# A change to a kernel

A Trainium2 kernel in raw Bass. Each change is traced through the code before it is run; then its result is given, and at the end why.

## The inputs

From the reference program:

~~~python
kernel_name = 'mk_perceiver_d1_seqx_r4_e1e522'
~~~

The reference program's inputs, by name, type and shape:

~~~text
x: float32 [64, 64, 256]
ctx_768: float32 [64, 256, 192]
L0_xattn_Wv: float32 [128, 256]
L0_xattn_bv: float32 [128]
L0_xattn_Wt: float32 [128, 192]
L0_xattn_bt: float32 [128]
L0_attn_wq: float32 [256, 256]
L0_attn_bq: float32 [256]
L0_attn_wk: float32 [256, 256]
L0_attn_bk: float32 [256]
L0_attn_wv: float32 [256, 256]
L0_attn_bv: float32 [256]
L0_attn_wo: float32 [256, 256]
L0_attn_bo: float32 [256]
L0_ffn_router_w: float32 [256, 14]
L0_ffn_w1: float32 [14, 256, 512]
L0_ffn_b1: float32 [14, 512]
L0_ffn_w2: float32 [14, 512, 256]
L0_ffn_b2: float32 [14, 256]
~~~

## The kernel

This version passes the check below. Parts that the changes do not touch are left out, as marked.

~~~python
from contextlib import ExitStack
import numpy as np
import concourse.bass as bass
from concourse import mybir
F32 = mybir.dt.float32
BF16 = mybir.dt.bfloat16
U32 = mybir.dt.uint32
I32 = mybir.dt.int32
ALU = mybir.AluOpType
ACT = mybir.ActivationFunctionType
AX = mybir.AxisListType
P = 128
B, S, D = 64, 64, 256
SC, DC, H = 256, 192, 128
NH, HD = 16, 16
E, F = 14, 512
NTOK = B * S
NT = NTOK // P
CK = DC // 2
KC = D // P
FC = F // P
# ... lines 22 to 24 left out
HG = RG // HD
VW = 2 * (HD + 1)
EW = KC * F + FC * D
NSLOT = NTOK // P + E - 1
EVEN = -(-(NTOK // P + E // 2) // 4) * 4
REGION = NTOK + P
PAD0 = 8
REC = 264
R_RSTD, R_MEAN, R_VAR, R_PROB, R_TOK = D, D + 1, D + 2, D + 3, D + 4
NOWHERE = 1 << 20
# ... lines 35 to 41 stand in the diff
            return
        if most is not None:
            value = min(value, most)
    engine.wait_ge(semaphore, value)
def run_steps(engine, step, first, last, lo=LO, hi=HI, turn=TURN):
    for i in range(first, lo):
        step(i, i % turn)
    with engine.Fori(0, (hi - lo) // turn) as n:
        for k in range(turn):
            step(n * turn + (lo + k), (lo + k) % turn)
    for i in range(hi, last):
        step(i, i % turn)
def live(t):
    return not isinstance(t, int) or 0 <= t < NT
# ... lines 56 to 61 left out
def within(t, part):
    return not isinstance(t, int) or part[0] <= t < part[1]
def arrivals(t, slot, ring, each):
# ... lines 65 to 71 stand in the diff
        def sb(name, shape, dtype=F32):
            return ctx.enter_context(nc.sbuf_tensor(name, shape, dtype))
        def sem(name):
            return ctx.enter_context(nc.semaphore(name))
        W = sb("W", [P, E * EW])
# ... lines 77 to 79 left out
        early = W[:, 3 * EW:3 * EW + 18 * P]
# ... lines 81 to 84 left out
        def rows(t):
            return tok[:, bass.ds(t * D, D)]
        wv_s = sb("wv_s", [P, KC, H])
# ... lines 88 to 96 stand in the diff
        bk_s = sb("bk_s", [P, KC])
        bv_s = sb("bv_s", [P, D])
# ... lines 99 to 101 left out
        ones = sb("ones", [P, P])
        ones16 = sb("ones16", [P, P], BF16)
        before16 = sb("before16", [P, P], BF16)
        mhalf = sb("mhalf", [P, 1])
        eps = sb("eps", [P, 1])
        zero_u = sb("zero_u", [P, 1], U32)
        token_of = sb("token_of", [P, 4, 1], U32)
        iota_e = sb("iota_e", [P, E])
        token_ids = sb("token_ids", [P, NT], U32)
        slot_no = sb("slot_no", [P, 1])
        slot_off = sb("slot_off", [P, 1])
        region0 = sb("region0", [P, E])
# ... lines 114 to 128 left out
        xnT = sb("xnT", [P, 2, D])
        stats = sb("stats", [P, 2, 6])
        mv = sb("mv", [P, 2, 2])
        vareps = sb("vareps", [P, 2, 1])
        rstd = sb("rstd", [P, 2, 1])
# ... lines 134 to 137 left out
        vv = sb("vv", [P, D])
        vvsum = sb("vvsum", [P, NH])
# ... lines 140 to 144 left out
        dot = sb("dot", [P, NH])
        coef = sb("coef", [P, NH])
        along = sb("along", [P, D])
# ... lines 148 to 170 stand in the diff
        origin = sb("origin", [NSLOT, E + 1])
        rise = sb("rise", [NSLOT, E])
# ... lines 173 to 179 left out
        psum = ctx.enter_context(nc.psum_tensor("psum", [P, 8 * 512], F32))
        def bank(n, width=512):
            return psum[:, n * 512:n * 512 + width]
        x_in = [sem(f"x_in{n}") for n in range(4)]
# ... lines 184 to 190 stand in the diff
            first_made
            a_consts_in consts_in zeroed consts_made vd_ones weights_in b2_in pads_out
            a_stats_raw a_stats a_vareps a_rstd a_xn a_xT_psum a_xT t_psum t_sbuf v_psum v_sbuf
            vnorm_psum vnorm_sbuf norms_psum dots_psum norms_sbuf norms_inv cos_sbuf tok_sum
# ... lines 195 to 202 stand in the diff
        s = {n: sem(n) for n in names}
# ... lines 204 to 211 stand in the diff
                    for to, source in rest:
                        sp.dma_start(to, source).then_inc(s["consts_in"], 16)
                need(sp, x_in[k], arrivals(i - 4, k, 4, 16))
                sp.dma_start(rows(i), x[bass.ds(i * P, P), :]).then_inc(x_in[k], 16)
# ... lines 216 to 254 left out
            sp.wait_ge(s["x3_ok"], NT)
            load_expert(E - 1)
# ... lines 257 to 264 stand in the diff
                at = sp.value_load(base_tab[0:1, bass.ds(i, 1)], min_val=0, max_val=E * REGION)
                sp.dma_start(slot_rec[:, k, :], routed[bass.ds(at, P), :]).then_inc(rec_in[k], 16)
                if isinstance(i, int) and i == part[1] - 1:
                    for t in range(i - 3, i + 1):
                        sp.wait_ge(y_out[t % 4], arrivals(t, t % 4, 4, 16))
            run_slots(sp, load_slot, 0, 0, used_tab)
        @block.gpsimd
        def _(pool):
# ... lines 273 to 277 left out
            def later_consts(i):
                if i < 4:
                    pool.memset(arena[:, i * 1024:(i + 1) * 1024], 0.0).then_inc(s["zeroed"], 1)
                elif i < 6:
                    half = 2 * NPAIR * VW
                    pool.memset(arena[:, 8192 + (i - 4) * half:8192 + (i - 3) * half], 0.0).then_inc(s["zeroed"], 1)
                    pool.memset((rec, pad_rec)[i - 4][:], 0.0).then_inc(s["zeroed"], 1)
                elif i == 6:
# ... lines 286 to 288 left out
                    pool.affine_select(out=before16[:, :], in_=before16[:, :], compare_op=ALU.is_gt, fill=0.0, base=0,
# ... lines 290 to 296 stand in the diff
                    pool.wait_ge(s["zeroed"], ZEROED)
                    pool.iota(pad_rec[:, R_TOK:R_TOK + 1].bitcast(U32), [[0, 1]], base=NOWHERE, channel_multiplier=0)\
                        .then_inc(s["consts_made"], 1)
            def context_step(i, k):
                t, p = i + 2, k % 2
                if live(t):
                    need(pool, s["a_stats"], t + 1)
                    pool.tensor_tensor(vareps[:, p], mv[:, p, 1:2], eps[:, :], ALU.add).then_inc(s["a_vareps"], 1)
                    need(pool, s["a_vareps"], t + 1)
                    need(pool, s["a_xn"], t - 1)
                    pool.tensor_tensor(rstd[:, p], vareps[:, p], mhalf[:, :], ALU.pow).then_inc(s["a_rstd"], 1)
                u, q = i - 2, k % 2
                if live(u):
                    need(pool, s["cos_sbuf"], u + 1)
                    pool.tensor_tensor(rows(u), rows(u), cos[:, q, :], ALU.add).then_inc(s["tok_sum"], 1)
# ... lines 312 to 332 stand in the diff
                if live(i):
                    need(pool, s["xn_ok"], i + 1)
                    pool.tensor_tensor(rows(i), rows(i), bo_s[:, :], ALU.add).then_inc(s["bo_added"], 1)
                if live(y):
                    need(pool, s["coef_ok"], y + 1)
                    v_y = v_s[:, (k - 3) % 4, :].rearrange("p (h d) -> p h d", h=NH)
                    pool.tensor_tensor(along[:, :].rearrange("p (h d) -> p h d", h=NH), v_y,
# ... lines 340 to 346 stand in the diff
                    need(pool, s["val_ok"], i + 1)
                    need(pool, s["vvsum_raw"], i)
                    pool.tensor_tensor(vv[:, :], v_s[:, k % 4, :], v_s[:, k % 4, :], ALU.mult).then_inc(s["vv_ok"], 1)
                if live(n):
                    p = k % 2
                    need(pool, s["stats_ok"], n + 1)
                    pool.tensor_tensor(vareps[:, p], mv[:, p, 1:2], eps[:, :], ALU.add).then_inc(s["vareps_ok"], 1)
# ... lines 354 to 359 stand in the diff
            context_step(NT - 1, 3)
            pool.wait_ge(s["a_xn"], NT)
# ... lines 362 to 370 stand in the diff
                    need(pool, s["g_y"], i + 1)
                    need(pool, s["g_token"], i + 1)
                if within(t, part):
# ... lines 374 to 376 left out
                    pool.tensor_tensor(token_of[:, r, :], slot_rec[:, r, R_TOK:R_TOK + 1].bitcast(U32), zero_u[:, :],
                                       ALU.add).then_inc(s["g_token"], 1)
# ... lines 379 to 385 left out
        def _(dve):
# ... lines 387 to 394 left out
            def context_step(i, k):
# ... lines 396 to 409 left out
                if live(u):
                    need(dve, s["norms_sbuf"], u + 1)
                    dve.reciprocal(rnorm[:, q, :], norm[:, q, :]).then_inc(s["norms_inv"], 1)
# ... lines 413 to 415 left out
                    dve.scalar_tensor_tensor(cos[:, q, :], rnorm[:, q, :], 1.0 / COS_EPS, bank(6 + q, SC),
                                             ALU.min, ALU.mult).then_inc(s["cos_sbuf"], 1)
                if isinstance(i, int) and i == HI:
# ... lines 419 to 538 stand in the diff
                    dve.tensor_tensor(prob[:, (k - 1) % 2, :].rearrange("p (h j) -> p h j", h=NH), s_ps,
                                      smax[:, :].unsqueeze(2).broadcast_to([P, NH, S]), ALU.subtract)\
# ... lines 541 to 547 left out
            attention_step(-1, 3)
# ... lines 549 to 557 stand in the diff
                instruction.then_inc(s["plan"], 1)
            def settle():
                dve.wait_ge(s["plan"], done[0])
# ... lines 561 to 627 left out
        def _(act):
# ... lines 629 to 632 left out
            def context_step(i, k):
# ... lines 634 to 643 left out
                if live(t):
                    need(act, s["t_psum"], t + 1)
                    act.activation(tT[:, p, :], bank(2 + p), ACT.Identity, bias=xbt_s[:, 0:1])
                    act.activation(tsq[:, p, :], bank(2 + p), ACT.Square, bias=xbt_s[:, 0:1]).then_inc(s["t_sbuf"], 1)
# ... lines 648 to 651 left out
                if live(t):
                    need(act, s["vnorm_psum"], t + 1)
# ... lines 654 to 666 stand in the diff
                        need(act, kd_in[p], arrivals(i - 2, p, 2, 64))
                    for c in range(KC):
# ... lines 669 to 678 stand in the diff
                    act.activation(probT[:, p, :], psum[:, 1024:2048], ACT.Copy).then_inc(s["pT_ok"], 1)
# ... lines 680 to 685 left out
                if live(y):
# ... lines 687 to 689 left out
                    act.activation(oT[:, q, :], bank(5, D), ACT.Copy).then_inc(s["oT_ok"], 1)
                if live(i):
                    need(act, s["k_ok"], i + 1)
                    for h in range(0, HC, 2):
                        r = slice(h * HD, (h + 1) * HD)
# ... lines 695 to 700 stand in the diff
                    act.activation(xnT[:, 1 - p, :], bank(5, D), ACT.Copy).then_inc(s["xT_ok"], 1)
                if live(u):
                    q = (k - 1) % 2
                    need(act, s["centred"], u + 1)
                    act.activation(prob[:, q, :], prob[:, q, :], ACT.Exp, scale=HD ** -0.5).then_inc(s["exp_ok"], 1)
                if live(u):
# ... lines 707 to 713 left out
                    act.activation(vd[0:S, q, 1, :, 0:HD], heads(v_swap[0:S, q, :], 0), ACT.Copy)
                    act.activation(vd[S:P, q, 1, :, HD + 1:VW - 1], heads(v_s[S:P, r, :], 1), ACT.Copy)\
# ... lines 716 to 722 stand in the diff
            act.wait_ge(s["plan_ok"], 3)
# ... lines 724 to 741 left out
        def _(pe):
            pe.wait_ge(s["a_consts_in"], 64)
            pe.wait_ge(s["first_made"], 5)
            def turn(tile, source, signal):
                for c in range(KC):
                    mm = pe.transpose(tile[:, c * P:(c + 1) * P], source[:, c * P:(c + 1) * P], ident[:, :])
                mm.then_inc(signal, 1)
            def context_step(i, k):
# ... lines 750 to 766 left out
                if live(u):
# ... lines 768 to 770 left out
                    for b in range(2):
                        h = slice(b * S, (b + 1) * S)
                        mm = pe.matmul(bank(4 + q, SC)[h, :], vnorm[:, q, h], tsq[:, q, b * SC:(b + 1) * SC],
# ... lines 774 to 776 left out
                    for b in range(2):
                        h = slice(b * S, (b + 1) * S)
                        mm = pe.matmul(bank(6 + q, SC)[h, :], vT[:, q, h], tT[:, q, b * SC:(b + 1) * SC],
                                       start=True, stop=True)
                    mm.then_inc(s["dots_psum"], 1)
                if live(t):
                    need(pe, s["a_xT"], n + 1, NT)
                    need(pe, s["v_sbuf"], t + 1)
# ... lines 785 to 795 stand in the diff
                        h = slice(b * S, (b + 1) * S)
                        for g in range(2):
                            r = slice(g * RG, (g + 1) * RG)
                            mm = pe.matmul(bank(g)[h, c * HG * S:(c + 1) * HG * S],
# ... lines 800 to 802 left out
                def before_scores():
                    if live(u):
                        q = (k - 1) % 2
                        need(pe, kd_in[q], arrivals(u, q, 2, 64))
# ... lines 807 to 823 stand in the diff
                    for m, weight in enumerate((wk_s, wq_s)):
                        for c in range(KC):
                            at = (m * KC + c) * P
                            for d in range(KC):
# ... lines 828 to 833 stand in the diff
                    for n in range(NPAIR):
                        mm = pe.transpose(psum[:, 1024 + n * P:1024 + (n + 1) * P], prob[:, p, n * P:(n + 1) * P],
# ... lines 836 to 882 stand in the diff
                            mm = pe.matmul(bank(7)[h, n * VW:(n + 1) * VW], probT[:, p, n * P + b * S:n * P + (b + 1) * S],
                                           vd[:, p, b, n, :], start=True, stop=True)
# ... lines 885 to 911 stand in the diff
                mm = pe.transpose(bank(0)[0:1, n * P:n * P + NSLOT], column[:, :], ident[0:NSLOT, 0:NSLOT])
            mm.then_inc(s["rows_psum"], 1)
            pe.wait_ge(s["plan_ok"], 3)
            pe.wait_ge(s["weights_in"], 16 * (HI - LO + 4))
            def expert_step(i, k, part):
                t, p, u, q = i + 1, k % 2, i - 1, (k - 1) % 2
                if within(i, part):
# ... lines 919 to 921 left out
                    for c in range(KC):
                        mm = pe.matmul(bank(p), xgT[:, p, c * P:(c + 1) * P], W[:, bass.ds(e * EW + c * F, F)],
# ... lines 924 to 945 left out
def rows_first(a, parts):
    n = a.shape[0] // parts
    return np.ascontiguousarray(a.reshape(parts, n, a.shape[1]).transpose(1, 0, 2))
def columns(a):
    return np.ascontiguousarray(a.reshape(-1, P).T)
def in_order(a):
    n = a.reshape(KC, 2, HG, HD, -1).transpose(1, 0, 2, 3, 4)
    return np.ascontiguousarray(n.reshape(a.shape))
def lay_out(x, ctx_768, L0_xattn_Wv, L0_xattn_bv, L0_xattn_Wt, L0_xattn_bt, L0_attn_wq, L0_attn_bq, L0_attn_wk,
# ... lines 955 to 958 left out
    return {
# ... lines 960 to 968 left out
        "woT": rows_first(in_order(L0_attn_wo.T), KC),
        "bq": columns(L0_attn_bq),
# ... lines 971 to 976 stand in the diff
        "b2": np.ascontiguousarray(L0_ffn_b2.reshape(1, E * D)),
# ... lines 978 to 988 left out
~~~

## The check

Each version is built for the chip and then run in the instruction-level simulator with its race detector on. The run must end, and the outputs must be finite and agree with the reference within bounds. A version can fail by a data race, a semaphore race, a deadlock, NaN or inf, wrong values, a read of memory that it has not written, or a refusal by the build. The simulator fills memory that was never written with NaN and refuses most reads of bytes that still belong to an earlier tile. The race detector takes semaphore waits and drains, with what follows from them, as order. Queue order serves between TensorE's matmuls and transposes, except in the row-tile case below; on another engine it does not order a compute instruction's write after an earlier compute instruction's read, whatever the distance. It also counts as data races, when nothing orders them, two engines on one PSUM bank and 32-partition quadrant, reads included; two matmuls from different row tiles of one tiling mode into one bank and quadrant; and two Pool instructions in which different Q7 cores both read or both write the same 16 partitions, the cores being counted from each operand's start partition. A wait on an engine's compute instruction covers its earlier compute instructions. Most reads of SBUF or PSUM bytes last written under another tensor's name are refused, padding included.

## Change 1, to the kernel above

~~~diff
--- before.py
+++ after.py
@@ -35,7 +35,11 @@
 LN_EPS, ATT_EPS, COS_EPS = 1e-5, 1e-8, 1e-8
 ZEROED, CONSTS = 8, 11
 LO, HI = 8, 28
+RING, RHI = 8, 24
+RESTS = 12
 TURN = 4
+GROUP = 4
+DX = D + E
 def need(engine, semaphore, value, most=None):
     if isinstance(value, int):
         if value <= 0:
@@ -65,7 +69,7 @@
     if isinstance(t, int):
         return each * (t // ring + 1)
     return (t - slot) * (each // ring) + each
-def build(nc, x, ctxT, wvT, wtT, xbv, xbt, wqT, wkT, avT, woT, bq, bk, bv, bo, routerT, weights, b1T, b2, out):
+def build(nc, x, ctxT, wvT, wtT, xbv, xbt, wqT, wkT, avT, woT, bq, bk, bv, bo, boc, woN, routerT, weights, b1T, b2, out):
     routed = nc.dram_tensor("routed", ((E + 1) * REGION, REC), F32).ap()
     ctx = ExitStack()
     with ctx:
@@ -88,9 +92,13 @@
         wt_s = sb("wt_s", [CK, 2, H])
         wq_s = sb("wq_s", [P, KC, D])
         wk_s = sb("wk_s", [P, KC, D])
-        av_s = sb("av_s", [P, KC, D])
-        wo_s = sb("wo_s", [P, KC, D])
+        av_s = sb("av_s", [P, KC, DX])
+        wo_s = sb("wo_s", [P, KC, DX])
+        woN_s = sb("woN_s", [P, KC, D])
         rt_s = sb("rt_s", [P, KC, E])
+        boc_s = sb("boc_s", [P, KC])
+        bor_s = sb("bor_s", [P, KC, E])
+        lbias = sb("lbias", [P, E])
         xbv_s = sb("xbv_s", [P, 1])
         xbt_s = sb("xbt_s", [P, 1])
         bq_s = sb("bq_s", [P, KC])
@@ -148,23 +156,25 @@
         o_f = sb("o_f", [P, 2, D])
         oT = sb("oT", [P, 2, D])
         stats3 = sb("stats3", [P, 6])
-        vareps3 = sb("vareps3", [P, 1])
-        x3n = sb("x3n", [P, 2, D])
-        x3T = sb("x3T", [P, 2, D])
-        rec = sb("rec", [P, 4, REC])
-        logit = sb("logit", [P, 2, E])
-        top8 = sb("top8", [P, 8])
-        arg8 = sb("arg8", [P, 8], U32)
-        argf = sb("argf", [P, 2, 1])
-        ntop = sb("ntop", [P, 2, 1])
-        onehot = sb("onehot", [P, 2, E], BF16)
-        earlier = sb("earlier", [P, 2, E], BF16)
-        expl = sb("expl", [P, E])
-        lsum = sb("lsum", [P, 2, 1])
-        ranked = sb("ranked", [P, E])
-        rank = sb("rank", [P, 1])
-        posf = sb("posf", [P, 1])
-        pos = sb("pos", [P, 4, 1], U32)
+        vareps3 = sb("vareps3", [P, GROUP])
+        rec = sb("rec", [P, RING, REC])
+        std = sb("std", [P, 4, 1])
+        l1 = sb("l1", [P, GROUP, E])
+        logit = sb("logit", [P, GROUP, E])
+        lmax = sb("lmax", [P, GROUP])
+        lc = sb("lc", [P, GROUP, E])
+        cand = sb("cand", [P, GROUP, E])
+        arg = sb("arg", [P, GROUP])
+        onehot = sb("onehot", [P, GROUP, E], BF16)
+        earlier = sb("earlier", [P, E], BF16)
+        esum = sb("esum", [P, E])
+        lcs = sb("lcs", [P, GROUP, E])
+        expl = sb("expl", [P, GROUP, E])
+        lsum = sb("lsum", [P, GROUP])
+        ranked = sb("ranked", [P, GROUP, E])
+        rank = sb("rank", [P, GROUP])
+        posf = sb("posf", [P, GROUP])
+        pos = sb("pos", [P, RING, 1], U32)
         counts = sb("counts", [NSLOT, E])
         plan_i = sb("plan_i", [NSLOT, E], I32)
         ends = sb("ends", [NSLOT, 2, PAD0 + E])
@@ -184,7 +194,7 @@
         ctx_in = [sem(f"ctx_in{n}") for n in range(4)]
         kd_in = [sem(f"kd_in{n}") for n in range(2)]
         swap_in = [sem(f"swap_in{n}") for n in range(2)]
-        rec_out = [sem(f"rec_out{n}") for n in range(4)]
+        rec_out = [sem(f"rec_out{n}") for n in range(RING)]
         rec_in = [sem(f"rec_in{n}") for n in range(4)]
         y_out = [sem(f"y_out{n}") for n in range(4)]
         names = """
@@ -195,8 +205,10 @@
             stats_raw stats_ok vareps_ok rstd_ok xn_ok xT_psum xT_ok qk_psum k_ok q_ok
             val_psum val_ok vv_ok vvsum_raw rvv_raw rvv_ok vd_ok kd_ok s_psum smax_ok centred exp_ok pT_psum pT_ok
             o_psum rsum_ok on_ok ov_ok dot_ok coef_ok along_ok of_ok oT_psum oT_ok wo_psum x3_ok
-            bo_added stats3_raw stats3_ok vareps3_ok rstd3_ok x3n_ok x3T_psum x3T_ok l_psum logit_ok
-            top_ok arg_ok argf_ok ntop_ok onehot_ok earlier_ok lsum_ok token_ok rank_psum ranked_ok rank_ok
+            bo_added stats3_raw stats3_ok vareps3_ok rstd3_ok std_ok l1_ok logit_ok
+            csum_psum centre_ok bor_ok fold_psum fold_ok
+            lmax_ok lc_ok cand_ok arg_ok onehot_ok rank_psum ranked_ok rank_ok esum_ok earlier_ok
+            lcs_ok expl_ok lsum_ok prob_ok token_ok
             posf_ok pos_ok count_psum plan columns_ok rows_psum plan_ok
             g_token g_xg g_xT_psum g_xT g_h_psum g_h g_hT_psum g_hT g_y_psum g_ysum g_y
         """.split()
@@ -204,8 +216,9 @@
         block = ctx.enter_context(nc.Block())
         @block.sync
         def _(sp):
-            rest = [(wq_s[:, :, :], wqT), (wk_s[:, :, :], wkT), (av_s[:, :, :], avT), (wo_s[:, :, :], woT),
+            rest = [(wq_s[:, :, :], wqT), (wk_s[:, :, :], wkT), (av_s[:, :, 0:D], avT), (wo_s[:, :, 0:D], woT),
                     (rt_s[:, :, :], routerT), (bq_s[:, :], bq), (bk_s[:, :], bk), (b1_s[:, :], b1T),
+                    (woN_s[:, :, :], woN), (boc_s[:, :], boc),
                     (bv_s[:, :], bv.broadcast_to([P, D])), (bo_s[:, :], bo.broadcast_to([P, D]))]
             def load_tokens(i, k):
                 if isinstance(i, int) and i == 4:
@@ -257,8 +270,8 @@
             sp.dma_start(b2_s, b2.broadcast_to([P, E * D])).then_inc(s["b2_in"], 16)
             sp.wait_ge(s["plan_ok"], 3)
             sp.wait_ge(s["pads_out"], 16)
-            for r in range(4):
-                sp.wait_ge(rec_out[r], arrivals(NT - 4 + r, r, 4, 16))
+            for r in range(RING):
+                sp.wait_ge(rec_out[r], arrivals(NT - RING + r, r, RING, 16))
             def load_slot(i, k, part):
                 need(sp, s["g_y"], i - 3)
                 need(sp, s["g_token"], i - 3)
@@ -290,7 +303,7 @@
                                        pattern=[[1, P]], channel_multiplier=-1).then_inc(s["consts_made"], 1)
                     pool.iota(token_ids[:, :], [[P, NT]], base=0, channel_multiplier=1).then_inc(s["consts_made"], 1)
                 elif i == 7:
-                    for tile, step, base, row in ((iota_e, 1, 0, 0), (region0, REGION, -P, 0), (slot_no, 0, 0, 1),
+                    for tile, step, base, row in ((iota_e, 1, -E, 0), (region0, REGION, -P, 0), (slot_no, 0, 0, 1),
                                                   (slot_off, 0, 0, -P)):
                         pool.iota(tile[:, :], [[step, tile.shape[1]]], base=base, channel_multiplier=row,
                                   allow_small_or_imprecise_dtypes=True).then_inc(s["consts_made"], 1)
@@ -312,21 +325,23 @@
                 if isinstance(i, int) and 0 <= i < LO:
                     later_consts(i)
             def attention_step(i, k):
-                y, w, x, n = i - 3, i - 4, i - 6, i + 2
+                y, w, x, n = i - 3, i - 4, i - 9, i + 2
                 if live(x):
-                    need(pool, s["pos_ok"], x + 1)
-                    need(pool, s["token_ok"], x + 1)
-                    need(pool, s["rstd3_ok"], x + 1)
-                if live(w):
-                    r = (k - 4) % 4
+                    grouped = x + GROUP - (k - 9) % GROUP
+                    need(pool, s["pos_ok"], grouped)
+                    need(pool, s["prob_ok"], grouped)
+                    need(pool, s["token_ok"], grouped)
+                    need(pool, s["rstd3_ok"], grouped)
+                if live(w) and k % GROUP == GROUP - 1:
+                    r = slice((k - 7) % RING, (k - 7) % RING + GROUP)
                     need(pool, s["stats3_ok"], w + 1)
-                    pool.tensor_tensor(vareps3[:, :], rec[:, r, R_VAR:R_VAR + 1], eps[:, :], ALU.add)\
-                        .then_inc(s["vareps3_ok"], 1)
-                    pool.tensor_copy(rec[:, r, R_TOK:R_TOK + 1].bitcast(U32), token_ids[:, bass.ds(w, 1)])\
-                        .then_inc(s["token_ok"], 1)
+                    pool.tensor_tensor(vareps3[:, :], rec[:, r, R_VAR], eps[:, :].broadcast_to([P, GROUP]), ALU.add)\
+                        .then_inc(s["vareps3_ok"], GROUP)
+                    pool.tensor_copy(rec[:, r, R_TOK].bitcast(U32), token_ids[:, bass.ds(w - 3, GROUP)])\
+                        .then_inc(s["token_ok"], GROUP)
                     need(pool, s["vareps3_ok"], w + 1)
-                    pool.tensor_tensor(rec[:, r, R_RSTD:R_RSTD + 1], vareps3[:, :], mhalf[:, :], ALU.pow)\
-                        .then_inc(s["rstd3_ok"], 1)
+                    pool.tensor_tensor(rec[:, r, R_RSTD], vareps3[:, :], mhalf[:, :].broadcast_to([P, GROUP]), ALU.pow)\
+                        .then_inc(s["rstd3_ok"], GROUP)
                 if live(y):
                     need(pool, s["on_ok"], y + 1)
                     pool.tensor_tensor(ov[:, :], o_n[:, :], v_s[:, (k - 3) % 4, :], ALU.mult).then_inc(s["ov_ok"], 1)
@@ -340,7 +355,7 @@
                                        coef[:, :].unsqueeze(2).broadcast_to([P, NH, HD]), ALU.mult)\
                         .then_inc(s["along_ok"], 1)
                 if live(x):
-                    r = (k - 6) % 4
+                    r = (k - 9) % RING
                     pool.indirect_dma_start(out=routed, out_offset=bass.IndirectOffsetOnAxis(ap=pos[:, r, :], axis=0),
                                             in_=rec[:, r, :], in_offset=None).then_inc(rec_out[r], 16)
                 if live(i):
@@ -354,6 +369,9 @@
                     need(pool, s["vareps_ok"], n + 1)
                     need(pool, s["xn_ok"], n - 1)
                     pool.tensor_tensor(rstd[:, p], vareps[:, p], mhalf[:, :], ALU.pow).then_inc(s["rstd_ok"], 1)
+                    need(pool, s["rstd_ok"], n + 1)
+                    need(pool, s["l1_ok"], n - 3)
+                    pool.tensor_tensor(std[:, (k + 2) % 4], vareps[:, p], rstd[:, p], ALU.mult).then_inc(s["std_ok"], 1)
             run_steps(pool, context_step, -2, NT - 1)
             pool.wait_ge(s["a_xn"], NT - 1)
             attention_step(-2, 2)
@@ -362,9 +380,9 @@
             attention_step(-1, 3)
             context_step(NT, 0)
             context_step(NT + 1, 1)
-            pool.wait_ge(s["consts_in"], 16 * 10)
+            pool.wait_ge(s["consts_in"], 16 * RESTS)
             pool.wait_ge(s["consts_made"], CONSTS)
-            run_steps(pool, attention_step, 0, NT + 6)
+            run_steps(pool, attention_step, 0, NT + 9, LO, RHI, RING)
             def expert_step(i, k, part):
                 t, r = i + 1, (k + 1) % 4
                 if within(i, part):
@@ -419,120 +437,137 @@
                     ones_of_values()
             def attention_step(i, k):
                 t, n, u, y, w, z = i + 1, i + 2, i - 1, i - 3, i - 4, i - 5
-                r, zp, zr = (k - 4) % 4, (k - 5) % 2, (k - 5) % 4
+                r = (k - 4) % RING
+                gather = live(w) and k % GROUP == GROUP - 1
+                settle = live(z) and k % GROUP == 0
+                done = slice(k % RING, k % RING + GROUP)
+                of_group = i - 3
+                of_last = i - 4
                 o_ps = bank(7, NH * (HD + 1)).rearrange("p (h d) -> p h d", h=NH)
+                rank_ps = bank(7)[:, 400:400 + GROUP * E].rearrange("p (t e) -> p t e", t=GROUP)
+                def each(column):
+                    return column.unsqueeze(2).broadcast_to([P, GROUP, E])
+                experts = iota_e[:, :].unsqueeze(1).broadcast_to([P, GROUP, E])
                 if live(w):
                     need(dve, s["wo_psum"], w + 1)
                     need(dve, s["bo_added"], w + 1)
-                    if not isinstance(w, int) or w >= 4:
-                        need(dve, rec_out[r], arrivals(w - 4, r, 4, 16))
+                    if not isinstance(w, int) or w >= RING:
+                        need(dve, rec_out[r], arrivals(w - RING, r, RING, 16))
                     dve.tensor_tensor(rec[:, r, 0:D], bank(6, D), rows(w), ALU.add).then_inc(s["x3_ok"], 1)
+                    need(dve, s["l1_ok"], w + 1)
+                    dve.tensor_tensor(logit[:, k % GROUP, :], bank(6)[:, D:DX], l1[:, k % GROUP, :], ALU.add)\
+                        .then_inc(s["logit_ok"], 1)
                 if live(y):
                     need(dve, s["o_psum"], y + 1)
                     dve.reciprocal(rsum[:, :], o_ps[:, :, HD]).then_inc(s["rsum_ok"], 1)
                 if live(w):
                     need(dve, s["x3_ok"], w + 1)
                     dve.bn_stats(stats3[:, :], rec[:, r, 0:D]).then_inc(s["stats3_raw"], 1)
-                if live(z):
-                    dve.max(top8[:, :], logit[:, zp, :]).then_inc(s["top_ok"], 1)
+                if gather:
+                    need(dve, s["logit_ok"], w + 1)
+                    dve.tensor_reduce(lmax[:, :], logit[:, :, :], AX.X, ALU.max).then_inc(s["lmax_ok"], GROUP)
                 if live(w):
                     need(dve, s["stats3_raw"], w + 1)
-                if live(z):
-                    need(dve, s["top_ok"], z + 1)
-                    dve.tensor_scalar(ntop[:, zp, :], top8[:, 0:1], -1.0, None, ALU.mult).then_inc(s["ntop_ok"], 1)
-                if live(w):
-                    dve.bn_aggr(rec[:, r, R_MEAN:R_MEAN + 2], stats3[:, :]).then_inc(s["stats3_ok"], 1)
-                if live(z):
-                    dve.max_index(arg8[:, :], top8[:, :], logit[:, zp, :]).then_inc(s["arg_ok"], 1)
                 if live(y):
                     need(dve, s["rsum_ok"], y + 1)
                     dve.tensor_tensor(o_n[:, :].rearrange("p (h d) -> p h d", h=NH), o_ps[:, :, 0:HD],
                                       rsum[:, :].unsqueeze(2).broadcast_to([P, NH, HD]), ALU.mult)\
                         .then_inc(s["on_ok"], 1)
-                if live(z):
-                    need(dve, s["arg_ok"], z + 1)
-                    dve.tensor_copy(argf[:, zp, :], arg8[:, 0:1]).then_inc(s["argf_ok"], 1)
+                if live(w):
+                    dve.bn_aggr(rec[:, r, R_MEAN:R_MEAN + 2], stats3[:, :]).then_inc(s["stats3_ok"], 1)
+                if settle:
+                    need(dve, s["rank_psum"], of_last)
+                    dve.tensor_tensor(ranked[:, :, :], rank_ps, onehot[:, :, :], ALU.mult)\
+                        .then_inc(s["ranked_ok"], GROUP)
+                if gather:
+                    need(dve, s["lmax_ok"], of_group)
+                    dve.tensor_tensor(lc[:, :, :], logit[:, :, :], each(lmax[:, :]), ALU.subtract)\
+                        .then_inc(s["lc_ok"], GROUP)
                 if live(t):
                     p = (k + 1) % 2
                     need(dve, s["rstd_ok"], t + 1)
                     need(dve, s["xT_psum"], t - 1)
                     dve.tensor_scalar(xn[:, p, :], rows(t), mv[:, p, 0:1], rstd[:, p], ALU.subtract, ALU.mult)\
                         .then_inc(s["xn_ok"], 1)
-                if live(z):
-                    need(dve, s["argf_ok"], z + 1)
-                    need(dve, s["rank_psum"], z - 1)
-                    dve.tensor_scalar(onehot[:, zp, :], iota_e[:, :], argf[:, zp, :], None, ALU.is_equal)\
-                        .then_inc(s["onehot_ok"], 1)
-                if live(w):
-                    need(dve, s["rstd3_ok"], w + 1)
-                    need(dve, s["x3T_psum"], w - 1)
-                    dve.tensor_scalar(x3n[:, k % 2, :], rec[:, r, 0:D], rec[:, r, R_MEAN:R_MEAN + 1],
-                                      rec[:, r, R_RSTD:R_RSTD + 1], ALU.subtract, ALU.mult).then_inc(s["x3n_ok"], 1)
+                if gather:
+                    need(dve, s["lc_ok"], of_group)
+                    dve.scalar_tensor_tensor(cand[:, :, :], lc[:, :, :], 0.0, experts, ALU.is_ge, ALU.mult)\
+                        .then_inc(s["cand_ok"], GROUP)
+                if settle:
+                    need(dve, s["rstd3_ok"], of_last)
+                    need(dve, s["expl_ok"], of_last - GROUP)
+                    dve.tensor_tensor(lcs[:, :, :], lc[:, :, :], each(rec[:, done, R_RSTD]), ALU.mult)\
+                        .then_inc(s["lcs_ok"], GROUP)
                 if live(i):
                     need(dve, s["val_psum"], i + 1)
                     need(dve, s["along_ok"], i - 3)
                     dve.tensor_tensor(v_s[:, k % 4, :], bank(6, D), bv_s[:, :], ALU.add).then_inc(s["val_ok"], 1)
+                    need(dve, s["std_ok"], i + 1)
+                    dve.scalar_tensor_tensor(l1[:, k % GROUP, :], bank(6)[:, D:DX], std[:, k % 4], lbias[:, :],
+                                             ALU.mult, ALU.add).then_inc(s["l1_ok"], 1)
+                if gather:
+                    need(dve, s["cand_ok"], of_group)
+                    dve.tensor_reduce(arg[:, :], cand[:, :, :], AX.X, ALU.min).then_inc(s["arg_ok"], GROUP)
                 if live(y):
                     need(dve, s["ov_ok"], y + 1)
                     dve.tensor_reduce(dot[:, :], ov[:, :].rearrange("p (h d) -> p h d", h=NH), AX.X, ALU.add)\
                         .then_inc(s["dot_ok"], 1)
+                if gather:
+                    need(dve, s["arg_ok"], of_group)
+                    dve.tensor_tensor(onehot[:, :, :], experts, each(arg[:, :]), ALU.is_equal)\
+                        .then_inc(s["onehot_ok"], GROUP)
+                if live(y):
                     need(dve, s["dot_ok"], y + 1)
                     need(dve, s["rvv_ok"], y + 1)
                     dve.tensor_tensor(coef[:, :], dot[:, :], rvv[:, (k - 3) % 4, :], ALU.mult).then_inc(s["coef_ok"], 1)
-                if live(u):
-                    need(dve, s["vv_ok"], u + 1)
-                    dve.tensor_reduce(vvsum[:, :], vv[:, :].rearrange("p (h d) -> p h d", h=NH), AX.X, ALU.add)\
-                        .then_inc(s["vvsum_raw"], 1)
+                if settle:
+                    need(dve, s["ranked_ok"], of_last)
+                    dve.tensor_reduce(rank[:, :], ranked[:, :, :], AX.X, ALU.add).then_inc(s["rank_ok"], GROUP)
                 if live(n):
                     q = k % 2
                     need(dve, s["tok_sum"], n + 1)
                     need(dve, s["vareps_ok"], n - 1)
                     dve.bn_stats(stats[:, q, :], rows(n)).then_inc(s["stats_raw"], 1)
                     need(dve, s["stats_raw"], n + 1)
-                if live(z):
-                    need(dve, s["onehot_ok"], z + 1)
-                    need(dve, s["rank_psum"], z)
-                    dve.tensor_tensor(earlier[:, 1 - zp, :], earlier[:, zp, :], onehot[:, zp, :], ALU.add)\
-                        .then_inc(s["earlier_ok"], 1)
+                if live(u):
+                    need(dve, s["vv_ok"], u + 1)
+                    dve.tensor_reduce(vvsum[:, :], vv[:, :].rearrange("p (h d) -> p h d", h=NH), AX.X, ALU.add)\
+                        .then_inc(s["vvsum_raw"], 1)
+                if settle:
+                    dve.tensor_reduce(esum[:, :], onehot[:, :, :].rearrange("p t e -> p e t"), AX.X, ALU.add)\
+                        .then_inc(s["esum_ok"], GROUP)
+                if settle:
+                    need(dve, s["rank_ok"], of_last)
+                    dve.scalar_tensor_tensor(posf[:, :], arg[:, :], float(REGION), rank[:, :], ALU.mult, ALU.add)\
+                        .then_inc(s["posf_ok"], GROUP)
                 if live(n):
                     dve.bn_aggr(mv[:, q, :], stats[:, q, :]).then_inc(s["stats_ok"], 1)
                 if live(y):
                     need(dve, s["along_ok"], y + 1)
                     need(dve, s["oT_psum"], y - 1)
                     dve.tensor_tensor(o_f[:, (k - 3) % 2, :], o_n[:, :], along[:, :], ALU.subtract).then_inc(s["of_ok"], 1)
-                if live(z):
-                    need(dve, s["rank_psum"], z + 1)
-                    need(dve, s["l_psum"], w + 1, NT)
-                    dve.tensor_tensor(ranked[:, :], bank(6)[:, 320:320 + E], onehot[:, zp, :], ALU.mult)\
-                        .then_inc(s["ranked_ok"], 1)
-                if live(w):
-                    need(dve, s["l_psum"], w + 1)
-                    need(dve, s["lsum_ok"], w - 1)
-                    dve.tensor_copy(logit[:, k % 2, :], bank(6)[:, 352:352 + E]).then_inc(s["logit_ok"], 1)
-                if live(z):
-                    need(dve, s["ranked_ok"], z + 1)
-                    dve.tensor_reduce(rank[:, :], ranked[:, :], AX.X, ALU.add).then_inc(s["rank_ok"], 1)
-                if live(z):
-                    need(dve, s["rank_ok"], z + 1)
-                    dve.scalar_tensor_tensor(posf[:, :], argf[:, zp, :], float(REGION), rank[:, :], ALU.mult, ALU.add)\
-                        .then_inc(s["posf_ok"], 1)
+                if settle:
+                    need(dve, s["esum_ok"], of_last)
+                    dve.tensor_tensor(earlier[:, :], earlier[:, :], esum[:, :], ALU.add).then_inc(s["earlier_ok"], GROUP)
+                    need(dve, s["posf_ok"], of_last)
+                    dve.tensor_scalar(pos[:, done, 0], posf[:, :], float(E * REGION), None, ALU.add)\
+                        .then_inc(s["pos_ok"], GROUP)
                 if live(u):
                     need(dve, s["vvsum_raw"], u + 1)
                     dve.tensor_scalar(vvsum[:, :], vvsum[:, :], ATT_EPS, None, ALU.add).then_inc(s["rvv_raw"], 1)
+                if settle:
+                    need(dve, s["expl_ok"], of_last)
+                    dve.tensor_reduce(lsum[:, :], expl[:, :, :], AX.X, ALU.add).then_inc(s["lsum_ok"], GROUP)
                 s_ps = psum[:, 0:NH * S].rearrange("p (h j) -> p h j", h=NH)
                 if live(u):
                     need(dve, s["s_psum"], u + 1)
                     dve.tensor_reduce(smax[:, :], s_ps, AX.X, ALU.max).then_inc(s["smax_ok"], 1)
-                if live(z):
-                    need(dve, s["lsum_ok"], z + 1)
-                    dve.reciprocal(rec[:, zr, R_PROB:R_PROB + 1], lsum[:, zp, :])
-                    need(dve, s["posf_ok"], z + 1)
-                    dve.tensor_copy(pos[:, zr, :], posf[:, :]).then_inc(s["pos_ok"], 1)
+                if settle:
+                    need(dve, s["lsum_ok"], of_last)
+                    dve.reciprocal(rec[:, done, R_PROB], lsum[:, :]).then_inc(s["prob_ok"], GROUP)
                 if live(u):
                     need(dve, s["rvv_raw"], u + 1)
                     dve.reciprocal(rvv[:, (k - 1) % 4, :], vvsum[:, :]).then_inc(s["rvv_ok"], 1)
-                if live(w):
-                    need(dve, s["logit_ok"], w + 1)
                 if live(u):
                     need(dve, s["smax_ok"], u + 1)
                     need(dve, s["pT_psum"], u - 1)
@@ -549,9 +584,20 @@
             context_step(NT, 0)
             context_step(NT + 1, 1)
             dve.wait_ge(s["a_xT_psum"], NT)
-            dve.wait_ge(s["consts_in"], 16 * 10)
+            dve.wait_ge(s["consts_in"], 16 * RESTS)
             dve.wait_ge(s["consts_made"], CONSTS)
-            run_steps(dve, attention_step, 0, NT + 5)
+            fold = bank(6)[:, 400:400 + 4 * E].rearrange("p (n e) -> p n e", e=E)
+            dve.wait_ge(s["csum_psum"], 1)
+            dve.scalar_tensor_tensor(av_s[:, :, D:DX], fold[:, 0:1, :].broadcast_to([P, KC, E]), -1.0 / D,
+                                     rt_s[:, :, :], ALU.mult, ALU.add).then_inc(s["centre_ok"], 1)
+            dve.wait_ge(s["centre_ok"], 1)
+            dve.tensor_tensor(bor_s[:, :, :], av_s[:, :, D:DX], boc_s[:, :].unsqueeze(2).broadcast_to([P, KC, E]),
+                              ALU.mult).then_inc(s["bor_ok"], 1)
+            dve.wait_ge(s["fold_psum"], 1)
+            dve.tensor_copy(wo_s[:, :, D:DX], fold[:, 1:1 + KC, :]).then_inc(s["fold_ok"], 1)
+            dve.tensor_copy(lbias[:, :], fold[:, 3, :]).then_inc(s["fold_ok"], 1)
+            dve.wait_ge(s["fold_ok"], 2)
+            run_steps(dve, attention_step, 0, NT + 5, LO, RHI, RING)
             done = [0]
             def plan(instruction):
                 done[0] += 1
@@ -654,13 +700,7 @@
                     act.activation(vnorm[:, p, :], bank(0)[:, 2 * P:3 * P], ACT.Copy).then_inc(s["vnorm_sbuf"], 1)
             run_steps(act, context_step, -1, NT + 1)
             def attention_step(i, k):
-                p, t, u, v, y, w, z = k % 2, i + 1, i - 1, i - 2, i - 3, i - 4, i - 5
-                if live(z):
-                    zp = (k - 5) % 2
-                    need(act, s["ntop_ok"], z + 1)
-                    need(act, s["pos_ok"], z - 1)
-                    act.activation(expl[:, :], logit[:, zp, :], ACT.Exp, bias=ntop[:, zp, :], accum_out=lsum[:, zp, :])\
-                        .then_inc(s["lsum_ok"], 1)
+                p, t, u, v, y, z = k % 2, i + 1, i - 1, i - 2, i - 3, i - 5
                 if live(i):
                     need(act, s["qk_psum"], i + 1)
                     if not isinstance(i, int) or i >= 2:
@@ -669,10 +709,6 @@
                         last = act.activation(kT[:, p, c * P:(c + 1) * P], bank(4)[:, c * P:(c + 1) * P],
                                               ACT.Identity, bias=bk_s[:, c:c + 1])
                     last.then_inc(s["k_ok"], 1)
-                if live(w):
-                    need(act, s["x3T_psum"], w + 1)
-                    need(act, s["l_psum"], w - 1)
-                    act.activation(x3T[:, p, :], bank(5, D), ACT.Copy).then_inc(s["x3T_ok"], 1)
                 if live(v):
                     need(act, s["pT_psum"], v + 1)
                     need(act, s["o_psum"], v - 1)
@@ -695,6 +731,10 @@
                         last = act.activation(kd[r, p, :, :, h % HG * S:(h % HG + 1) * S],
                                               kT[r, p, :].rearrange("p (c b j) -> p c b j", c=KC, b=2), ACT.Copy)
                     last.then_inc(s["kd_ok"], 1)
+                if live(z) and k % GROUP == 0:
+                    need(act, s["lcs_ok"], z + 1)
+                    need(act, s["lsum_ok"], z - 3)
+                    act.activation(expl[:, :, :], lcs[:, :, :], ACT.Exp).then_inc(s["expl_ok"], GROUP)
                 if live(t):
                     need(act, s["xT_psum"], t + 1)
                     need(act, s["val_psum"], t - 1)
@@ -716,7 +756,7 @@
                         .then_inc(s["vd_ok"], 1)
             attention_step(-1, 3)
             act.preload_act_table(ACT.Exp)
-            act.wait_ge(s["consts_in"], 16 * 10)
+            act.wait_ge(s["consts_in"], 16 * RESTS)
             act.wait_ge(s["vd_ones"], 9)
             run_steps(act, attention_step, 0, NT + 5)
             act.preload_act_table(ACT.Gelu)
@@ -785,11 +825,11 @@
                     pe.matmul(bank(0)[:, 2 * P:3 * P], ones[:, :], vsq[:, p, :], start=True, stop=True)\
                         .then_inc(s["vnorm_psum"], 1)
             run_steps(pe, context_step, -1, NT + 1)
-            pe.wait_ge(s["consts_in"], 16 * 10)
+            pe.wait_ge(s["consts_in"], 16 * RESTS)
             pe.wait_ge(s["consts_made"], CONSTS)
             pe.wait_ge(s["norms_sbuf"], NT)
             def attention_step(i, k):
-                p, t, u, v, y, w, z = k % 2, i + 1, i - 1, i - 2, i - 3, i - 4, i - 5
+                p, t, u, v, y, w = k % 2, i + 1, i - 1, i - 2, i - 3, i - 4
                 def scores(c):
                     q = (k - 1) % 2
                     for b in range(2):
@@ -807,17 +847,14 @@
                         need(pe, s["q_ok"], u + 1)
                         need(pe, s["kd_ok"], u + 1)
                         need(pe, s["centred"], u)
-                def first_scores():
+                def all_scores():
                     if live(u):
                         scores(0)
-                def second_scores():
-                    if live(u):
                         scores(1).then_inc(s["s_psum"], 1)
                 early = isinstance(i, int) and i == NT
                 if early:
                     before_scores()
-                    first_scores()
-                    second_scores()
+                    all_scores()
                 if live(i):
                     need(pe, s["xT_ok"], i + 1)
                     need(pe, s["q_ok"], i)
@@ -828,6 +865,8 @@
                                 mm = pe.matmul(bank(4)[:, at:at + P], weight[:, d, c * P:(c + 1) * P],
                                                xnT[:, p, d * P:(d + 1) * P], start=d == 0, stop=d == KC - 1)
                     mm.then_inc(s["qk_psum"], 1)
+                if not early:
+                    before_scores()
                 if live(v):
                     need(pe, s["exp_ok"], v + 1)
                     need(pe, s["pT_ok"], v)
@@ -836,47 +875,40 @@
                                           ident[:, :])
                     mm.then_inc(s["pT_psum"], 1)
                 if live(i):
-                    need(pe, s["val_ok"], i)
-                    need(pe, s["x3_ok"], i - 3)
+                    need(pe, s["l1_ok"], i)
+                    need(pe, s["logit_ok"], i - 3)
+                    if isinstance(i, int) and i == 0:
+                        pe.wait_ge(s["fold_ok"], 2)
                     for d in range(KC):
-                        mm = pe.matmul(bank(6, D), xnT[:, p, d * P:(d + 1) * P], av_s[:, d, :], start=d == 0,
+                        mm = pe.matmul(bank(6, DX), xnT[:, p, d * P:(d + 1) * P], av_s[:, d, :], start=d == 0,
                                        stop=d == KC - 1)
                     mm.then_inc(s["val_psum"], 1)
                 if not early:
-                    before_scores()
-                if live(w):
-                    need(pe, s["x3n_ok"], w + 1)
-                    need(pe, s["oT_ok"], w + 1)
-                    need(pe, s["xT_ok"], i + 1, NT)
-                    turn(bank(5), x3n[:, p, :], s["x3T_psum"])
-                if not early:
-                    first_scores()
-                if live(z):
-                    zp = (k - 5) % 2
-                    need(pe, s["val_ok"], i + 1, NT)
-                    need(pe, s["earlier_ok"], z)
-                    need(pe, s["onehot_ok"], z + 1)
-                    pe.matmul(bank(6)[:, 320:320 + E], before16[:, :], onehot[:, zp, :], start=True, stop=False)
-                    pe.matmul(bank(6)[:, 320:320 + E], ones16[:, :], earlier[:, zp, :], start=False, stop=True)\
-                        .then_inc(s["rank_psum"], 1)
-                if live(w):
-                    need(pe, s["x3T_ok"], w + 1)
-                    need(pe, s["val_ok"], i + 1, NT)
-                    for d in range(KC):
-                        mm = pe.matmul(bank(6)[:, 352:352 + E], x3T[:, p, d * P:(d + 1) * P], rt_s[:, d, :],
-                                       start=d == 0, stop=d == KC - 1)
-                    mm.then_inc(s["l_psum"], 1)
-                if not early:
-                    second_scores()
+                    all_scores()
                 if live(y):
                     q = (k - 3) % 2
                     need(pe, s["of_ok"], y + 1)
-                    need(pe, s["x3T_ok"], w + 1, NT)
+                    need(pe, s["xT_ok"], i + 1, NT)
                     turn(bank(5), o_f[:, q, :], s["oT_psum"])
+                if live(w) and k % GROUP == GROUP - 1:
+                    rank_ps = bank(7)[:, 400:400 + GROUP * E].rearrange("p (t e) -> p t e", t=GROUP)
+                    need(pe, s["on_ok"], v, NT)
+                    need(pe, s["ranked_ok"], i - 3 - GROUP)
+                    need(pe, s["earlier_ok"], i - 3 - GROUP)
+                    need(pe, s["onehot_ok"], i - 3)
+                    pe.matmul(rank_ps, before16[:, :], onehot[:, :, :], start=True, stop=False)
+                    pe.matmul(rank_ps, ones16[:, :], earlier[:, :].unsqueeze(1).broadcast_to([P, GROUP, E]),
+                              start=False, stop=False)
+                    for back in range(1, GROUP):
+                        mm = pe.matmul(rank_ps[:, back:, :], ones16[:, :], onehot[:, 0:GROUP - back, :],
+                                       start=False, stop=back == GROUP - 1)
+                    mm.then_inc(s["rank_psum"], GROUP)
                 if live(v):
                     need(pe, s["pT_ok"], v + 1)
                     need(pe, s["vd_ok"], v + 1)
                     need(pe, s["on_ok"], v)
+                    if k % GROUP == 0:
+                        need(pe, s["ranked_ok"], i - 4)
                     for n in range(NPAIR):
                         for b in range(2):
                             h = slice(b * S, (b + 1) * S)
@@ -885,27 +917,38 @@
                     mm.then_inc(s["o_psum"], 1)
                 if live(t):
                     need(pe, s["xn_ok"], t + 1)
-                    need(pe, s["x3T_ok"], w + 1)
+                    need(pe, s["xT_ok"], t)
                     need(pe, s["oT_ok"], y + 1)
                     turn(bank(5), xn[:, 1 - p, :], s["xT_psum"])
                 if live(y):
-                    need(pe, s["x3_ok"], y)
-                    need(pe, s["val_ok"], i + 1, NT)
+                    need(pe, s["logit_ok"], y)
+                    need(pe, s["l1_ok"], i + 1, NT)
                     need(pe, s["oT_ok"], y + 1)
-                    need(pe, s["logit_ok"], w + 1, NT)
-                    need(pe, s["ranked_ok"], z + 1, NT)
                     for d in range(KC):
-                        mm = pe.matmul(bank(6, D), oT[:, q, d * P:(d + 1) * P], wo_s[:, d, :], start=d == 0,
+                        mm = pe.matmul(bank(6, DX), oT[:, q, d * P:(d + 1) * P], wo_s[:, d, :], start=d == 0,
                                        stop=d == KC - 1)
                     mm.then_inc(s["wo_psum"], 1)
             attention_step(-1, 3)
             pe.wait_ge(s["cos_sbuf"], NT - 1)
+            fold = bank(6)[:, 400:400 + 4 * E].rearrange("p (n e) -> p n e", e=E)
+            for a in range(KC):
+                mm = pe.matmul(fold[:, 0, :], ones[:, :], rt_s[:, a, :], start=a == 0, stop=a == KC - 1)
+            mm.then_inc(s["csum_psum"], 1)
+            pe.wait_ge(s["centre_ok"], 1)
+            for d in range(KC):
+                for a in range(KC):
+                    pe.matmul(fold[:, 1 + d, :], woN_s[:, a, d * P:(d + 1) * P], av_s[:, a, D:DX], start=a == 0,
+                              stop=a == KC - 1)
+            pe.wait_ge(s["bor_ok"], 1)
+            for a in range(KC):
+                mm = pe.matmul(fold[:, 3, :], ones[:, :], bor_s[:, a, :], start=a == 0, stop=a == KC - 1)
+            mm.then_inc(s["fold_psum"], 1)
             attention_step(0, 0)
             pe.wait_ge(s["cos_sbuf"], NT)
             run_steps(pe, attention_step, 1, NT + 5)
             pe.wait_ge(s["earlier_ok"], NT)
             pe.wait_ge(s["on_ok"], NT)
-            pe.matmul(bank(7)[:, 384:384 + E], ones16[:, :], earlier[:, NT % 2, :], start=True, stop=True)\
+            pe.matmul(bank(7)[:, 384:384 + E], ones16[:, :], earlier[:, :], start=True, stop=True)\
                 .then_inc(s["count_psum"], 1)
             pe.wait_ge(s["columns_ok"], 1)
             for n, column in enumerate((slot_e, slot_b)):
@@ -971,6 +1014,8 @@
         "bk": columns(L0_attn_bk),
         "bv": in_order(L0_attn_bv).reshape(1, D),
         "bo": np.ascontiguousarray(L0_attn_bo.reshape(1, D)),
+        "boc": columns(L0_attn_bo),
+        "woN": rows_first(in_order(L0_attn_wo.T).T, KC),
         "routerT": rows_first(L0_ffn_router_w, KC),
         "weights": np.ascontiguousarray(np.stack([w1, w2], axis=1).reshape(2 * E, P, EW // 2)),
         "b1T": np.ascontiguousarray(L0_ffn_b1.reshape(E * FC, P).T),
~~~

### Trace

1. The hunks, in order.
 - Constants: RING=8, RHI=24, RESTS=12, GROUP=4, DX=270.
 - `build` gains boc and woN.
 - Tiles: av_s and wo_s widened to DX; new woN_s, boc_s, bor_s, lbias, std, l1, lmax, lc, cand, arg, esum, lcs; x3n, x3T, top8 and the like removed; rec and pos get 8 slots.
 - Semaphores: rec_out has 8, names changed.
 - SP: 12 rest loads, tail wait over 8 rings.
 - iota_e base becomes -E.
 - Pool: x becomes i-9, group work at k%4==3, std added, loop to NT+9 with `LO, RHI, RING`.
 - DVE: gather and settle in groups, setup of the fold, loop 8..24 by 8.
 - ACT: x3T copy removed, one Exp per group.
 - PE: fold in bank 6 columns 400..455, matmuls 270 wide, rank in bank 7 columns 400..455, router matmul and transpose removed.
 - Host: boc and woN arrays.

2. Constant loads: do the counts agree? The list holds wq, wk, av, wo, rt, bq, bk, b1, woN, boc, bv, bo, which is 12. All four waits use `16 * RESTS`. The destination `av_s[:, :, 0:D]` leaves columns 256..269 to DVE's centre write. Counts agree.

3. Fold algebra. `fold[:, 0]` is ones.T @ rt, the column sums; av_s[:, :, D:DX] = rt - sum/D. `fold[:, 1+d]` has lhsT[p, i] = woN[a*128+p, d*128+i], which gives row d*128+i of wo times the centred router. `fold[:, 3]` gives bo times it on all partitions. l1 = std*(xn @ Rc) + lbias; std = vareps*rstd = sqrt(vareps). Because Rc's columns sum to zero, logit = (x3 - mean) @ R, with rstd3 applied later in lcs. The result matches the softmax on normalised rows.

4. Fold ordering on bank 6. The even context slot's last use is u=30, covered by `pe.wait_ge(s["cos_sbuf"], NT - 1)`. DVE reads column group 0 after csum_psum, and PE writes again only after centre_ok. DVE reads the rest after fold_psum; PE's val matmul at i=0 waits `fold_ok` 2. Each start group finishes before the next starts, so clearing the bank's bits loses no sum. Closed.

5. Argmax. experts is -14..-1; cand is that value where lc>=0, else 0; min gives idx-14. posf = arg*REGION + rank, and pos adds E*REGION, so idx*4224 + rank, below 2^24. Plan lines are left out, so another use of iota_e there cannot be checked.

6. DVE groups. Gather at i=7 (w=3): logit slots 0..3 hold tokens 0..3, counts of_group=4. Settle at i=8 (k=0): slots 0..3, of_last=4. At i=12 (k=4): slots 4..7. Middle trip i=20, k=4: tokens 12..15 in slots 4..7. Last settle i=36: k=4, tokens 28..31. Inside the Fori the smallest i is 8, so w=4 and z=3 are both real tokens.

7. Is the DVE ring wait right with a symbolic w? `arrivals(w - RING, r, RING, 16)` gives (t-slot)*2+16. For i=8, w=4, t=-4, slot 4: 0. For i=12, w=8, t=0, slot 0: 16. Both correct for one DMA per token.

8. Bank 7. PE writes rank at k=3, then o for v in the same step. DVE reads rank at the next step's settle, which follows its `o_psum` wait for that v, so PE's o writes have ended. The following o matmul waits `ranked_ok` at k%4==0. Ordered, and columns 400..455 miss o's 0..271 and the counts at 384..397.

9. Bank 6 and bank 5. The val matmul waits l1_ok i and logit_ok i-3; wo waits `l1_ok` i+1 and `logit_ok` y. DVE's l1 read follows its v_s read. Bank 5 readers are now only ACT copies, waited through xT_ok and oT_ok. The removed x3T waits guarded a use that is gone.

10. ACT Exp: lcs_ok z+1 at i=8 is 4, satisfied by DVE's settle at i=8; expl reuse waits lsum_ok z-3. DVE rewrites lcs after expl_ok of the previous group. Ordered.

11. Pool scatter. x is now i-9, while the loop is `run_steps(pool, attention_step, 0, NT + 9, LO, RHI, RING)` with lo = 8. In run_steps the steps 0..7 get ints, where `live(x)` is False. The Fori starts at i = n*8 + 8 + k. For n=0, k=0, i=8 and x=-1. Is that trip suppressed? `live(t)` is `not isinstance(t, int) or 0 <= t < NT`; here t is an expression on the loop register, so it returns True. The earlier offset of 6 gave x=2 there, which was a real token.

12. What runs at that trip: grouped = -1 + 4 - (-9 % 4) = -1+4-3 = 0, so all four waits pass at once. Then r = (0-9) % 8 = 7, and the indirect DMA reads offsets `pos[:, 7, :]` and data `rec[:, 7, :]`. rec was zeroed at i=4 by `pool.memset((rec, pad_rec)[i - 4][:], 0.0)`. pos slot 7 is written only by the settle's `pos[:, done, 0]` with done=4:8, at DVE's i=12.

13. Could DVE have done i=12 before Pool's i=8? DVE at i=12 needs Pool's products of later steps (its live(y) branch waits along_ok 10, produced in Pool's i=12). So pos slot 7 is unwritten on every schedule. No printed line initialises pos; left-out Pool and DVE lines could, but none shows it.

14. Consequences beyond it: the extra DMA adds 16 to rec_out[7], so later waits on slot 7 are one delivery early. Also DVE at i=11 (w=7) waits rec_out[7] >= 0 only and writes rec slot 7 while that DMA may read it, a data race as well. Both come after the offset read.

15. Upper end: Pool's Fori ends at i=23, x=14; the int steps run to 40, x=31. The group slices at k=3 and 7 give slots 4..7 and 0..3, and `.bitcast` on strided columns is a plain 4-byte view. No fault there. The SBUF total cannot be formed from the printed lines.

16. Ranking: the token -1 scatter at Pool's first loop trip is certain and reads never-written pos offsets; the race on rec slot 7 and the early count follow from it. If the race check reported first it would be a data race, but the unwritten read comes earlier in time. The forecast is a read of unwritten memory.

Verdict before the run: it reads memory that it has not written, or goes out of bounds (chance of passing: 4 in 100).

### Result

The version read memory that it had not written, or went out of bounds.

~~~text
RuntimeError: Attempt to read data for sbuf tensor pos (id: 81) accessed memory that's uninitialized
~~~

## Trying a fix

Steps 11 to 13 found this fault: the uninitialized read of `pos` is slot 7, scattered for x = -1 at Pool's first `Fori` trip. Pool's loop must start at i = 9; moving both its bounds by one keeps two trips of eight and the slot numbers.

~~~diff
--- before.py
+++ after.py
@@ -383,5 +383,5 @@
             pool.wait_ge(s["consts_in"], 16 * RESTS)
             pool.wait_ge(s["consts_made"], CONSTS)
-            run_steps(pool, attention_step, 0, NT + 9, LO, RHI, RING)
+            run_steps(pool, attention_step, 0, NT + 9, LO + 1, RHI + 1, RING)
             def expert_step(i, k, part):
                 t, r = i + 1, (k + 1) % 4
~~~

Step 8 now gets an integer, so its scatter for token -1 is dropped. The loop covers i = 9 to 24, x = 0 to 15, and `k` still equals i modulo 8. The group wait at i = 9 is 4, met by DVE's settle at 8. The largest n is 26, still a real token, and `rec_out[7]` ends at 64. The remaining risk is a second fault hidden behind this one, likely in the left-out plan lines that may use `iota_e`. Chance of passing: 83 in 100.

The patched version passed the check.

The run confirms that the read is gone once Pool's register loop starts at i=9; the patched version was not run on a chip. The patch cures the fault, adds no order and gives up no part of the change. The forecast has the group wait at i=9 "met by DVE's settle at 8". That holds for `pos_ok` and `prob_ok`; `token_ok` and `rstd3_ok` come from Pool's own i=7. No other place needs mending.

## Why change 1 failed

The rule comes from the code: every step run inside the `Fori` must have real tokens at all its offsets, because `live` is True for any symbolic t. Before the change a largest lag of 6 kept that rule.

A chip would be harmed (not run): the scatter goes to offsets left over in SBUF. The Trainium skill's page on debugging hangs gives an invalid DMA address as a cause of an abort.

The trace in hindsight. The forecast was right, and for the real cause. Steps 11 and 12 decided it, and both hold.

Step 13 left open whether an unprinted line initialises `pos`; the message settles that none had filled the bytes read. Step 5 left open another use of `iota_e` in the plan lines; the patched version keeps that base, so the check found no fault there.

Step 14 named a second fault: at i=11 DVE waits (-1-7)*2+16 = 0 on `rec_out[7]` and may write record slot 7 under the stray DMA, and the count runs 16 ahead. The patched version has neither, since the scatter for x=-1 is gone.

To carry over. When a change deepens a stage's lag in a loop split into int steps and a register loop, whose liveness test is True for any symbolic index, subtract the largest lag from the register loop's first index and check that the result is a real token.
